# A change to a kernel

A Trainium2 kernel in raw Bass. Each change is traced through the code before it is run; then its result is given, and at the end why.

## The inputs

From the reference program:

~~~python
kernel_name = 'mk_gps_d1_gnn_r32_a1e355'
~~~

The reference program's inputs, by name, type and shape:

~~~text
x: float32 [3125, 256]
src: int32 [50000]
dst: int32 [50000]
edge_weight: float32 [50000]
L0_gnn_W: float32 [512, 256]
L0_gnn_b: float32 [256]
L0_mix_w_qkv: float32 [768, 256, 5]
L0_mix_bn_gamma: float32 [768]
L0_mix_bn_beta: float32 [768]
L0_mix_w_dw: float32 [768, 1, 5]
L0_mix_w_pw: float32 [768, 32, 1]
L0_mix_w_res: float32 [256, 512, 1]
L0_mix_b_res: float32 [256]
L0_ffn_Wr: float32 [256, 8]
L0_ffn_br: float32 [8]
L0_ffn_ln_g: float32 [8, 256]
L0_ffn_ln_b: float32 [8, 256]
L0_ffn_W1: float32 [8, 256, 1024]
L0_ffn_b1: float32 [8, 1024]
L0_ffn_W2: float32 [8, 1024, 256]
L0_ffn_b2: float32 [8, 256]
~~~

## The kernel

This version passes the check below. Parts that the changes do not touch are left out, as marked.

~~~python
from contextlib import ExitStack
import numpy as np
import concourse.bass as bass
from concourse import mybir
ALU = mybir.AluOpType
ACT = mybir.ActivationFunctionType
AX = mybir.AxisListType.X
F32 = mybir.dt.float32
BF16 = mybir.dt.bfloat16
F16 = mybir.dt.float16
I32 = mybir.dt.int32
I16 = mybir.dt.int16
ds = bass.ds
N, C, E = 3125, 256, 50000
T = 125
NT = N // T
EC = E // T
KC = 20
NK = EC // KC
GE = 32
NQ = GE
NF = 4
CODE = 0x1000
ROW = 0xFFF
TOP = 0x3000
LOW = 0x3FFF
EG = 8
BG = 128 // GE
KG = (KC * T + 2 * NT * (GE - 1)) // GE
assert NK * KC == EC and KG <= 128
GM = (EC * T + NT * (GE - 1)) // GE
EB = -(-GM // BG)
SB = -(-GM // EG)
EU = SB + NT - 1
EN = 2 * EU
UP = 228
RS = 8
RL = 3
BQ = 100
assert SB <= 2 * BQ and EU <= UP and UP % 12 == 0
SPARE = 2 * BQ * EG
MID = float(KG * GE // 2)
Q3 = 768
OC = Q3 // 128
NG = 16
TC = 500
NE, H = 8, 1024
TB = (2 * N + NE * 127) // 128
ZG = NE + 2
ZW = C + ZG
LA = [0, 3, 6, 9, 12, 13]
LN_ = 3
WIDE = 6
ROUND = 12582912.0
CEIL = 127.0 / 128 - 0.5 + 1.0 / 256
FLOOR = -0.5 + 1.0 / 256
SR = 8
YB = 5
AHEAD = 10
EARLY = 3
G0 = OC * 7
G1 = G0 + 9
GT = 16
GH = 6
SEG = NT + 3
def up(n):
    return (n - 1.0) / n - 0.5 + 0.5 / n
def down(n):
    return -0.5 + 0.5 / n
LN_EPS = 1e-5
MAXNORM = float(np.float32(1.0 - 1e-5))
REACH = float(np.arctanh(np.float64(MAXNORM)))
MIN_NORM = 1e-15
ATT_EPS = 1e-15
GR = 2 * RS
def need(eng, sem, count):
    if isinstance(count, int) and count <= 0:
        return
    eng.wait_ge(sem, count)
def over(eng, count, ring, body, ahead=0, peel=1):
    last = (count - ahead) // ring
    for t in range(min(peel * ring, count)):
        body(t, t % ring, t // ring)
    if last > peel:
        with eng.Fori(peel, last) as i:
            for s in range(ring):
                body(i * ring + s, s, i)
    for t in range(max(peel, last) * ring, count):
        body(t, t % ring, t // ring)
def tiles_to(k):
    return AHEAD + min((NT - AHEAD) * k // (NK - 1), NT - AHEAD)
def third(t):
    return (t + 1) // 3
def mark(seg):
    return G1 + (EU - GT - G1) * seg // SEG
def build(nc, io):
    with ExitStack() as ctx:
        def sb(name, shape, dt=F32):
            return ctx.enter_context(nc.sbuf_tensor(name, shape, dt))
        def sem(name):
            return ctx.enter_context(nc.semaphore(name))
        A = sb("arena_a", [128, OC * N])
        CC = sb("arena_c", [128, NT * C + 2 * N + GR * C])
        D = sb("arena_d", [128, 4 * H])
        ED = sb("arena_e", [128, 4 * H])
        X = sb("x", [128, NT, C])
# ... lines 107 to 112 left out
        def cutter(area):
            at = [0]
            def cut(n, dt=F32):
                a = area[:, at[0]:at[0] + n]
                at[0] += n
                return a if dt == F32 else a.bitcast(dt)
            return cut
        HC = A[:, :].rearrange("p (j n) -> p j n", j=OC)
        W1 = A[:, 0:NE * 2 * H].rearrange("p (e k h) -> p e k h", e=NE, k=2)
        b2s = A[:, NE * 2 * H:NE * 2 * H + NE * C].rearrange("p (e c) -> p e c", e=NE)
        ACC = CC[0:T, 2 * N:2 * N + NT * C].rearrange("p (t c) -> p t c", t=NT)
        S = CC[:, 0:2 * N]
        HT = S.rearrange("p (k n) -> p k n", k=2)
        R = CC[:, NT * C + 2 * N:]
# ... lines 127 to 145 left out
        mean_, var_ = [cut(NT)[0:T, :] for _ in range(2)]
# ... lines 147 to 250 left out
        xsb = [ED[:, 2880 + ZW * s:2880 + ZW * s + ZW] for s in range(4)]
# ... lines 252 to 255 left out
        lg, oh1, oh2, cand, t1, t2 = [cut(200)[0:T, :].rearrange("p (t e) -> p t e", t=NT) for _ in range(6)]
        cs, pos, logit0 = [cut(200)[0:T, :] for _ in range(3)]
        m1, m2, i1, i2, e21, den1 = [cut(NT)[0:T, :] for _ in range(6)]
        sl = cut(2 * NT)[0:T, :].rearrange("p (t c) -> p t c", t=NT)
        bexp, bend, adj8 = [cut(NE)[0:T, :] for _ in range(3)]
# ... lines 261 to 267 left out
        cut = cutter(bn)
        fetch, home = [cut(TB, I32) for _ in range(2)]
        lcol, ocol = [cut(TB) for _ in range(2)]
        gates = sb("gates", [128, ZG * NT])[0:T, :].rearrange("p (t e) -> p t e", t=NT)
        rz, zbias = gates[:, :, NE], gates[:, :, NE + 1]
        wcol = cut(4)
        pone, ppad = [cut(1) for _ in range(2)]
        expert_row = CC[:, NE * 8 * C:NE * 8 * C + TB].bitcast(I32)
        ps = ctx.enter_context(nc.psum_tensor("ps", [128, 8, 512], F32))
        psf = ps[:, :, :].rearrange("p b n -> p (b n)")
        def unit_sums(u):
            return ps[0:T, 6 + u % 2, 0:C]
# ... lines 280 to 285 left out
        dve_step, pool_step = sem("dve_step"), sem("pool_step")
        row_in = sem("row_in")
        row_out = sem("row_out")
        act_go = sem("act_go")
        mix_added, m_gb = sem("mixing_added"), sem("m_gb")
# ... lines 291 to 320 left out
        tok_slots = sem("token_slots_ready")
        z_out, g_ready, g_out = sem("z_stored"), sem("gates_ready"), sem("gates_stored")
        base_out = sem("out_base_stored")
        l_hot, l_own, l_tile, l_mm, l_idx = sem("list_hot"), sem("list_owner"), sem("list_tile"), sem("list_mm"), sem("list_indices")
        w1_in, w2_in, b_in = sem("w1_in"), sem("w2_in"), sem("b_in")
        xs_in = [sem(f"xs_in{k}") for k in range(4)]
        m_xt, m_xe, m_g1, m_ge, m_g2, m_y = [sem("m_" + n) for n in ("xt", "xe", "g1", "ge", "g2", "y")]
        m_w1, dve_go = sem("m_w1"), sem("dve_go")
        gate_w = sem("gate_weights_ready")
        m_bias = sem("m_bias_added")
        m_wc, m_xn = sem("m_wc"), sem("m_rows_normalised")
# ... lines 332 to 334 left out
        def _(sp):
# ... lines 336 to 371 left out
            def load_w2(e):
                sp.dma_start(W2[:, e, :, :], io["W2"][e]).then_inc(w2_in, 16)
            sp.wait_ge(u_rows, 1)
            left = {}
            for s in range(SB):
                d = s - (RS - RL)
                if d >= 0:
# ... lines 379 to 382 left out
                    sp.wait_ge(g_mm, sp.compute_val(left.pop(d) + 1))
                    sp.sem_inc(freed, 1)
                for b in range(2 * s, min(2 * s + 2, EB)):
                    sp.wait_ge(gth[b % GR], 16 * (b // GR + 1))
                sp.sem_inc(landed, 1)
            sp.wait_ge(mixed, 1)
            sp.wait_ge(g_mm, EU)
            for e in range(NE):
                sp.dma_start(W1[:, e, :, :], io["W1"][e]).then_inc(w1_in, 16)
            z_t = io["z_d"].rearrange("(p t) c -> p t c", p=T)
            for u in range(5):
                t = 5 * u
                sp.wait_ge(n_x, t + 5 - third(t + 4))
                sp.wait_ge(n_p, third(t + 4))
                sp.dma_start(z_t[0:112, t:t + 5, 0:C], X[0:112, t:t + 5, :]).then_inc(z_out, 16)
                sp.dma_start(z_t[112:T, t:t + 5, 0:C], X[112:T, t:t + 5, :]).then_inc(z_out, 16)
            for e in (7, 3, 4):
                load_w2(e)
            sp.wait_ge(g_ready, 1)
            sp.dma_start(z_t[0:112, :, C:ZW], gates[0:112, :, :]).then_inc(g_out, 16)
            sp.dma_start(z_t[112:T, :, C:ZW], gates[112:T, :, :]).then_inc(g_out, 16)
            sp.wait_ge(xs_in[0], 16)
            sp.wait_ge(xs_in[1], 16)
            for e in (5, 6):
                load_w2(e)
            sp.dma_start(b2s, io["b2"].partition_broadcast(128)).then_inc(b_in, 16)
            out_t = io["out"][0:N, :].rearrange("(p t) c -> p t c", p=T)
            for u in range(5):
                t = 5 * u
                sp.dma_start(out_t[0:112, t:t + 5, :], X[0:112, t:t + 5, :]).then_inc(base_out, 16)
                sp.dma_start(out_t[112:T, t:t + 5, :], X[112:T, t:t + 5, :]).then_inc(base_out, 16)
        @block.gpsimd
        def _(pool):
            P = nc.gpsimd
            count = [0]
            def chain(ins):
                count[0] += 1
                ins.then_inc(pool_step, 1)
                pool.wait_ge(pool_step, count[0])
# ... lines 422 to 459 left out
            chain(P.tensor_tensor(gcmp, gcmp, koff_k, ALU.mult))
            pool.sem_inc(e_offs, 1)
            P.iota(iota_u, [[1, UP]], base=0, channel_multiplier=0, allow_small_or_imprecise_dtypes=True).then_inc(pool_c, 1)
            for k in range(1, NK):
# ... lines 464 to 466 left out
            for k in range(NK):
                pool.wait_ge(e_stage, k + 1)
                pool.indirect_dma_start(io["rec_d"], bass.IndirectOffsetOnAxis(didx[:, k:k + 1], 0), stage[:, k, :], None).then_inc(e_scat, 16)
            pool.wait_ge(u_steps, 1)
            P.memset(bd, 0.0).then_inc(bd_zeroed, 1)
# ... lines 472 to 474 left out
            for b in range(EB):
# ... lines 476 to 479 left out
                at = (2 * (b // 2 // BQ) + b % 2) * BQ + b // 2 % BQ
                pool.indirect_dma_start(ring[:, b % GR, :], None, io["y_d"],
                                        bass.IndirectOffsetOnAxis(gix[:, at:at + 1], 0)).then_inc(gth[b % GR], 16)
            pool.wait_ge(g_acc, EU)
            pool.wait_ge(mixed, 1)
            for t in range(2, NT, 3):
                chain(P.tensor_scalar(ACC[:, t, :], ACC[:, t, :], 0.0, None, ALU.max))
                P.tensor_tensor(X[0:T, t, :], ACC[:, t, :], X[0:T, t, :], ALU.add).then_inc(n_p, 1)
            lift = [T, NT, NE]
            pool.wait_ge(gate_w, 1)
            P.tensor_tensor(lg, oh1, wgt1.unsqueeze(2).to_broadcast(lift), ALU.mult)
            chain(P.tensor_tensor(cand, oh2, wgt2.unsqueeze(2).to_broadcast(lift), ALU.mult))
            P.tensor_tensor(gates[:, :, 0:NE], lg, cand, ALU.add).then_inc(g_ready, 1)
            pool.wait_ge(l_idx, 1)
            pool.wait_ge(z_out, 32 * (NT // 5))
            pool.wait_ge(g_out, 32)
            def fetch_tokens(b):
                need(pool, m_xt, b - 3)
                need(pool, m_wc, b - 3)
                pool.indirect_dma_start(xsb[b % 4], None, io["z_d"],
                                        bass.IndirectOffsetOnAxis(fetch[:, b:b + 1], 0)).then_inc(xs_in[b % 4], 16)
            for b in range(3):
                fetch_tokens(b)
            for b in range(TB):
                if b + 3 < TB:
                    fetch_tokens(b + 3)
                pool.wait_ge(m_bias, b + 1)
                if b == 0:
                    pool.wait_ge(base_out, 32 * (NT // 5))
                need(pool, added, 16 * b)
                pool.indirect_dma_start(io["out"], bass.IndirectOffsetOnAxis(home[:, b:b + 1], 0), ysb[b % 2], None,
                                        compute_op=ALU.add, oob_is_err=True).then_inc(added, 16)
            pool.wait_ge(added, 16 * TB)
# ... lines 513 to 526 left out
            def turn(t):
                pe.wait_ge(hb_ready, t + 1)
                need(pe, tp_evac, t - 1)
                for k in range(2):
                    mm = nc.tensor.transpose(ps[:, 4 - 2 * (t % 2), 128 * k:128 * k + T],
                                             hb[t % 2][:, 128 * k:128 * k + 128], ident[0:T, 0:T])
                mm.then_inc(tp_done, 1)
            def nodes(t):
                pe.wait_ge(tp_evac, t + 1)
                need(pe, y_ready, t - 2)
                need(pe, acc_ready, t - 2)
                for k in range(2):
                    mm = nc.tensor.matmul(ps[0:T, 5 + t % 3, :], HT[:, k, T * t:T * t + T], gnn2[:, k, :], start=(k == 0), stop=(k == 1))
                mm.then_inc(y_mm, 1)
            def tile(t):
                if t + 1 < NT:
                    turn(t + 1)
                nodes(t)
# ... lines 545 to 616 left out
            def project(n):
                i, j = n // OC, n % OC
                w = min(TC, N - i * TC)
                need(pe, qk_act, n - OC + 1)
                for k in range(2):
                    mm = nc.tensor.matmul(ps[:, j, 0:w], wq[:, k, 128 * j:128 * j + 128], HT[:, k, i * TC:i * TC + w],
                                          start=(k == 0), stop=(k == 1))
                mm.then_inc(qk_mm, 1)
# ... lines 625 to 629 left out
            def channel_rows(t):
                pe.wait_ge(hc_ready, OC)
                pe.wait_ge(qk_act, OC * 7)
                need(pe, a_h, t)
                for j in range(OC):
                    mm = nc.tensor.transpose(psf[0:T, 128 * j:128 * j + 128], HC[:, j, T * t:T * t + T], ident)
                mm.then_inc(p_h, 1)
            def channel_sums(t):
                pe.wait_ge(bd_ready, 1)
                need(pe, a_s, t)
                for j in range(OC):
                    mm = nc.tensor.matmul(psf[0:T, 1024 + 128 * j:1152 + 128 * j], HC[:, j, T * t:T * t + T], bd[:, j, :],
                                          start=True, stop=True)
                mm.then_inc(p_s, 1)
            def mix_transpose(t):
                pe.wait_ge(v_at, 5 * (t + 1))
                need(pe, a_oT, t)
                for k in range(4):
                    mm = nc.tensor.transpose(ps[:, 4, 128 * k:128 * k + T], o[t % 2][:, 128 * k:128 * k + 128], ident[0:T, 0:T])
                mm.then_inc(p_tr, 1)
            def mix_out(t):
                pe.wait_ge(a_oT, t + 1)
                need(pe, a_out, t)
                for k in range(4):
                    mm = nc.tensor.matmul(ps[0:T, 5, 0:C], oT[t % 2][:, k, :], wres[:, k, :],
                                          start=(k == 0), stop=(k == 3))
                mm.then_inc(p_ft, 1)
# ... lines 657 to 678 left out
            def logits(t):
                pe.wait_ge(z_T, t + 1)
                for k in range(2):
                    mm = nc.tensor.matmul(ps[0:T, 7, NE * t:NE * (t + WIDE)], zT[t % 2][:, k, :],
                                          Wr[:, k, :].unsqueeze(1).to_broadcast([128, WIDE, NE]), start=(k == 0), stop=(k == 1))
                mm.then_inc(z_lg, 1)
            def token_transposes(t):
                if t % 3 == 2:
                    pe.wait_ge(n_p, third(t))
                else:
                    pe.wait_ge(n_x, t + 1 - third(t))
                need(pe, z_T, t - 1)
                for k in range(2):
                    mm = nc.tensor.transpose(ps[:, t % 2, 128 * k:128 * k + T], X[0:T, t, 128 * k:128 * k + 128], ident[0:T, 0:T])
                mm.then_inc(z_tr, 1)
# ... lines 694 to 715 left out
            def ex_x(b, s, r):
                need(pe, m_xn, b + 1)
                need(pe, m_xe, 2 * b)
                for k in range(2):
                    mm = nc.tensor.transpose(ps[:, 6, 128 * k:128 * k + 128], xsb[s][:, 128 * k:128 * k + 128], ident)
                mm.then_inc(m_xt, 1)
            def ex_1(b, s):
                need(pe, m_xe, 2 * (b + 1))
                need(pe, m_w1, b + 1)
                need(pe, m_ge, b - 1)
                for j in range(8):
                    for k in range(2):
                        mm = nc.tensor.matmul(psf[:, 1024 * s + 128 * j:1024 * s + 128 * j + 128],
                                              W1b[s][:, k, 128 * j:128 * j + 128], xeT[s][:, k, :],
                                              start=(k == 0), stop=(k == 1))
                mm.then_inc(m_g1, 1)
            def ex_2(b, s, e):
                need(pe, m_ge, b + 1)
                need(pe, m_y, b - 1)
                out = ps[:, 4 + s, 0:C]
                for k in range(8):
                    mm = nc.tensor.matmul(out, gel[s][:, 128 * k:128 * k + 128], W2[:, ds(e, 1), k, :], start=(k == 0), stop=(k == 7))
                mm.then_inc(m_g2, 1)
            def expert_of(b):
                return pe.value_load(expert_row[0:1, ds(b, 1)], min_val=0, max_val=NE - 1)
            ex_x(0, 0, 0)
            def experts(b, s, r):
                ex_1(b, s % 2)
                if not isinstance(b, int) or b + 1 < TB:
                    ex_x(b + 1, (s + 1) % 4, r + (s + 1) // 4)
                if isinstance(b, int) and b == 1:
                    pe.wait_ge(w2_in, 16 * NE)
                if not isinstance(b, int) or b >= 1:
                    ex_2(b - 1, (s + 1) % 2, expert_of(b - 1))
# ... lines 750 to 752 left out
        def _(act):
# ... lines 754 to 756 left out
            act.wait_ge(row_in, 1)
            nc.scalar.activation(nrm, tmpa, ACT.Sqrt).then_inc(row_out, 1)
            act.wait_ge(row_in, 2)
            nc.scalar.activation(tmpb, tmpa, ACT.Sqrt).then_inc(row_out, 1)
            act.wait_ge(row_in, 3)
            nc.scalar.activation(tmpc, tmpa, ACT.Ln).then_inc(row_out, 1)
            act.wait_ge(ln_ready, 1)
            def make_h(t):
                need(act, tp_done, t - 1)
                nc.scalar.activation(hb[t % 2], X[0:T, t, :], ACT.Identity, bias=hbias[:, t:t + 1],
                                     scale=scl[:, t:t + 1]).then_inc(hb_ready, 1)
            def turn_out(t):
                if t == 5:
                    act.wait_ge(filled, 16)
                act.wait_ge(tp_done, t + 1)
                nc.scalar.activation(HT[:, :, T * t:T * t + T],
                                     ps[:, 4 - 2 * (t % 2), 0:256].rearrange("p (k n) -> p k n", k=2)[:, :, 0:T],
                                     ACT.Copy).then_inc(tp_evac, 1)
            def nodes_out(t):
                act.wait_ge(y_mm, t + 1)
                need(act, y_out[t % YB], 16 * (t // YB))
                nc.scalar.activation(ybuf[t % YB], ps[0:T, 5 + t % 3, C:2 * C], ACT.Copy, scale=rs1[:, t:t + 1]).then_inc(y_ready, 1)
                nc.scalar.activation(ACC[:, t, :], ps[0:T, 5 + t % 3, 0:C], ACT.Copy, scale=rs1[:, t:t + 1]).then_inc(acc_ready, 1)
            def tile(t):
                if t + 2 < NT:
                    make_h(t + 2)
                if t + 1 < NT:
                    turn_out(t + 1)
                nodes_out(t)
            def stage_out(k):
                act.wait_ge(e_mm, k + 1)
                nc.scalar.activation(stage[:, k, :].rearrange("p (e f) -> p f e", f=NF),
                                     ps[:, k % 2, 0:NF * NQ].rearrange("p (f q) -> p f q", f=NF), ACT.Copy).then_inc(e_stage, 1)
# ... lines 790 to 794 left out
            def carry_out(k):
                act.wait_ge(e_left, k + 1)
                nc.scalar.activation(carry[k % 2].rearrange("p (f e) -> p f e", f=NF),
                                     ps[0:NT, 3, 0:NF * NQ].rearrange("p (e f) -> p f e", f=NF), ACT.Copy).then_inc(e_carry, 1)
# ... lines 799 to 809 left out
            def select(b):
                if b >= EN:
                    return
                act.wait_ge(hot_ready, b // 8 + 1)
                need(act, g_mm, (b - SR) // 2 + 1)
                nc.scalar.activation(sel[b % SR], hot[b // 8 % 2][:, :, b % 8], ACT.Copy, scale=wcols[:, b:b + 1]).then_inc(selm, 1)
            def project_out(n):
                i, j = n // OC, n % OC
                w = min(TC, N - i * TC)
                act.wait_ge(qk_mm, n + 1)
                nc.scalar.activation(HC[:, j, i * TC:i * TC + w], ps[:, j, 0:w], ACT.Copy).then_inc(qk_act, 1)
            AH = 6
# ... lines 822 to 827 left out
            act.wait_ge(row_in, 4)
            nc.scalar.activation(bnt, bnt, ACT.Sqrt).then_inc(row_out, 1)
            act.wait_ge(bn_ready, 1)
            for j in range(OC):
# ... lines 832 to 835 left out
            def rows_out(t):
                act.wait_ge(p_h, t + 1)
                need(act, v_at, 5 * (t - 1))
                h = psf[0:T, 0:Q3]
                nc.scalar.activation(ab[t % 2][:, 0:Q3], h, ACT.Copy)
                need(act, a_s, t)
                nc.scalar.activation(squares, h, ACT.Square, accum_out=sq_h[:, t:t + 1]).then_inc(a_h, 1)
            def sums_out(t):
                act.wait_ge(p_s, t + 1)
                s2 = psf[0:T, 1024:1024 + Q3]
                v_out = ab[t % 2][:, Q3:].rearrange("p (g c) -> p g c", g=8)
                v_in = s2.rearrange("p (g c) -> p g c", g=8)
                nc.scalar.activation(v_out[:, :, 0:64], v_in[:, :, 0:64], ACT.Relu)
                nc.scalar.activation(v_out[:, :, 64:96], v_in[:, :, 64:96], ACT.Copy)
                act.wait_ge(a_h, t + 1)
                nc.scalar.activation(squares, s2, ACT.Square, accum_out=sq_s[:, t:t + 1]).then_inc(a_s, 1)
                act.wait_ge(a_s, t + 1)
                nc.scalar.activation(root[:, t:t + 1], sq_h[:, t:t + 1], ACT.Sqrt, bias=sq_s[:, t:t + 1]).then_inc(a_root, 1)
            def denominators(t):
                act.wait_ge(v_eps, t + 1)
                nc.scalar.activation(den[t % 2].rearrange("p (g c) -> p g c", g=NG),
                                     ab[t % 2].rearrange("p (g c) -> p g c", g=NG)[:, :, 64:96], ACT.Identity,
                                     bias=epsc[:, t:t + 1]).then_inc(a_den, 1)
            def mix_copy(t):
                act.wait_ge(p_tr, t + 1)
                need(act, p_ft, t - 1)
                nc.scalar.activation(oT[t % 2], ps[:, 4, :].rearrange("p (k n) -> p k n", k=4)[:, :, 0:T], ACT.Copy).then_inc(a_oT, 1)
                need(act, a_sq, t)
                nc.scalar.activation(osq, o[t % 2], ACT.Square, accum_out=o2[:, t:t + 1]).then_inc(a_sq, 1)
            def mix_store(t):
                act.wait_ge(p_ft, t + 1)
                nc.scalar.activation(HC[0:T, 0:4, T * t:T * t + C // 4],
                                     ps[0:T, 5, 0:C].rearrange("p (q c) -> p q c", q=4), ACT.Copy).then_inc(a_out, 1)
# ... lines 869 to 889 left out
            act.wait_ge(a_sq, NT)
            nc.scalar.activation(tmpa, o2, ACT.Sqrt).then_inc(row_out, 1)
            for t in range(NT):
                if t % 4 == 3:
# ... lines 894 to 901 left out
            act.wait_ge(f2_ready, NT)
            nc.scalar.activation(tmpa, f2, ACT.Sqrt).then_inc(row_out, 1)
            act.wait_ge(row_in, 5)
            nc.scalar.activation(tmpb, tmpa, ACT.Tanh).then_inc(row_out, 1)
            for b in range(2 * (EU - GT + GH) + AH, EN):
                select(b)
            for t in range(NT):
                act.wait_ge(z_tr, t + 1)
                need(act, z_lg, t - 1)
                nc.scalar.activation(zT[t % 2], ps[:, t % 2, 0:256].rearrange("p (k n) -> p k n", k=2)[:, :, 0:T], ACT.Copy).then_inc(z_T, 1)
                if t == NT - 2:
                    act.wait_ge(row_in, 6)
                    nc.scalar.activation(tmpb, tmpa, ACT.Sqrt).then_inc(row_out, 1)
            act.wait_ge(row_in, 7)
            nc.scalar.activation(tmpb, tmpa, ACT.Sqrt).then_inc(row_out, 1)
            act.wait_ge(row_in, 8)
            nc.scalar.activation(e21, e21, ACT.Exp).then_inc(row_out, 1)
            for g in range(len(LA) - 1):
                n = LA[g + 1] - LA[g]
                act.wait_ge(l_hot, g + 1)
                nc.scalar.activation(owner[g % 2][:, 0:n, 1, :, :], owner[g % 2][:, 0:n, 0, :, :], ACT.Copy, scale=pone[0:T, :]).then_inc(l_own, 1)
            def gelu(b, s, r):
                need(act, m_g1, b + 1)
                need(act, m_gb, 3 * (b + 1))
                need(act, m_g2, b - 1)
                for j in range(8):
                    ins = nc.scalar.activation(gel[s % 2][:, 128 * j:128 * j + 128],
                                               psf[:, 1024 * (s % 2) + 128 * j:1024 * (s % 2) + 128 * j + 128], ACT.Gelu,
                                               bias=b1c[s % 2][:, j:j + 1])
                ins.then_inc(m_ge, 1)
                if not isinstance(b, int) or b >= 1:
                    y_copy(b - 1, (s + 3) % 4)
            def y_copy(b, s):
                need(act, m_g2, b + 1)
                need(act, m_wc, b + 1)
                need(act, added, 16 * (b - 1))
                nc.scalar.activation(ysb[s % 2], ps[:, 4 + s % 2, 0:C], ACT.Copy, scale=wcol[:, s:s + 1]).then_inc(m_y, 1)
# ... lines 939 to 941 left out
        def _(v):
            V = nc.vector
            count = [0]
            def chain(ins):
                count[0] += 1
                ins.then_inc(dve_step, 1)
                v.wait_ge(dve_step, count[0])
# ... lines 949 to 982 left out
            def layer_aggr():
                chain(V.tensor_tensor(tmpa, stats[:, :, 2], stats[:, :, 5], ALU.add))
                V.tensor_tensor(mean_, stats[:, :, 1], stats[:, :, 4], ALU.add)
                chain(V.tensor_tensor(tmpb, stats[:, :, 1], stats[:, :, 4], ALU.subtract))
                chain(V.scalar_tensor_tensor(tmpb, tmpb, 0.25, tmpb, ALU.mult, ALU.mult))
                chain(V.tensor_scalar(mean_, mean_, 0.5, None, ALU.mult))
                chain(V.scalar_tensor_tensor(var_, tmpa, 1.0 / C, tmpb, ALU.mult, ALU.add))
            layer_aggr()
            chain(V.tensor_scalar(tmpa, var_, LN_EPS, None, ALU.add))
            v.sem_inc(row_in, 1)
            tk = "p (t k) -> p t k"
            kt = "p (k t) -> p k t"
            v.wait_ge(e_cnt, 1)
            V.tensor_copy(tot_b, ps[0:T, 0, 0:NT * NK]).then_inc(e_totb, 1)
            v.wait_ge(row_out, 1)
            chain(V.reciprocal(rstd, nrm))
            chain(V.tensor_tensor(tmpa, var_, rstd, ALU.mult))
            V.scalar_tensor_tensor(tmpa, tmpa, float(C), rstd, ALU.mult, ALU.mult).then_inc(row_in, 1)
# ... lines 1001 to 1004 left out
            gcum_k, gfirst_k = gcum.rearrange(kt, k=NK), gfirst.rearrange(kt, k=NK)
            v.wait_ge(row_out, 2)
            chain(V.tensor_scalar(nrm, tmpb, MIN_NORM, None, ALU.max))
            chain(V.tensor_scalar(tmpb, nrm, MAXNORM, None, ALU.min))
            V.tensor_scalar(cc_, tmpb, -1.0, 1.0, ALU.mult, ALU.add)
            chain(V.tensor_scalar(tmpa, tmpb, 1.0, None, ALU.add))
            chain(V.reciprocal(cc_, cc_))
            V.tensor_tensor(tmpa, tmpa, cc_, ALU.mult).then_inc(row_in, 1)
            chain(V.tensor_tensor(sq_h, tmpb, tmpb, ALU.mult))
            chain(V.tensor_scalar(sq_s, sq_h, 0.2, 1.0 / 3, ALU.mult, ALU.add))
            chain(V.tensor_tensor(sq_s, sq_s, sq_h, ALU.mult))
            chain(V.tensor_scalar(sq_s, sq_s, 1.0, None, ALU.add))
            chain(V.reciprocal(nrm, nrm))
            v.wait_ge(row_out, 3)
            chain(V.scalar_tensor_tensor(s1, tmpc, 0.5, nrm, ALU.mult, ALU.mult))
            chain(V.tensor_tensor(sq_s, sq_s, s1, ALU.subtract))
# ... lines 1021 to 1023 left out
            chain(V.tensor_tensor(scl, rstd, s1, ALU.mult))
            V.reciprocal(rs1, s1)
            V.scalar_tensor_tensor(hbias, mean_, -1.0, scl, ALU.mult, ALU.mult).then_inc(ln_ready, 1)
            below, before_ = in_tile, delta
            V.tensor_scalar(ng, gcum2, 1.0 / GE, up(GE), ALU.mult, ALU.add)
# ... lines 1029 to 1036 left out
            chain(V.scalar_tensor_tensor(ebase, ps[0:T, 1, 0:NT * NK], -MID, koff[0:T, :], ALU.add, ALU.add))
            v.sem_inc(e_groups, 1)
            for u in range(5):
                V.tensor_tensor(prod[:, 5 * u:5 * u + 5, :, :], member[:, 5 * u:5 * u + 5, :, :],
# ... lines 1041 to 1045 left out
            chain(V.tensor_tensor(nblk, bcum, nblk, ALU.subtract))
            v.sem_inc(e_small, 1)
            chain(V.tensor_tensor(ng_t[:, :, 0:NK - 1], ng_t[:, :, 0:NK - 1], below_t[:, :, 1:NK], ALU.subtract))
            last_k = below[:, 0:(NK - 1) * NT].rearrange("p (k t) -> p k t", t=NT)
# ... lines 1050 to 1056 left out
            def slots(lo, hi):
                cols = slice(KC * lo, KC * hi)
                chain(V.tensor_scalar(pa.rearrange("p (k c) -> p k c", k=NK)[:, lo:hi, :],
                                      ps[0:T, 3, 0:EC].rearrange("p (c k) -> p k c", c=KC)[:, lo:hi, :], MID, None, ALU.add))
                chain(V.tensor_scalar(pb[:, cols], pa[:, cols], 1.0 / GE, down(GE), ALU.mult, ALU.add))
                chain(V.tensor_scalar(e_p[:, cols], pb[:, cols], ROUND, -ROUND, ALU.add, ALU.add))
                chain(V.scalar_tensor_tensor(e_q[:, cols], e_p[:, cols], -float(GE), pa[:, cols], ALU.mult, ALU.add))
# ... lines 1064 to 1127 left out
            HB = NT // 2
            def bias(lo, hi):
                V.tensor_tensor(ACC[:, lo:hi, :], ACC[:, lo:hi, :], bg[0:T, :].unsqueeze(1).to_broadcast([T, hi - lo, C]),
                                ALU.add).then_inc(acc_init, 1)
# ... lines 1132 to 1141 left out
            def unpack(f):
                raw = ps[:, (1, 2, 5, 6)[f], 0:2 * UP].bitcast(I16).rearrange("p (n h) -> p n h", h=2)[:, :, 1]
                return V.tensor_scalar(code[f], raw, -float(CODE), 0.0, ALU.add, ALU.max)
# ... lines 1145 to 1156 left out
            def hots(n):
                if 8 * n >= EN:
                    return
                need(v, selm, min(8 * (n - 1), EN))
                V.tensor_tensor(hot[n % 2], rowb[:, 8 * n:8 * n + 8].unsqueeze(1).to_broadcast([128, T, 8]), iota_g,
                                ALU.is_equal).then_inc(hot_ready, 1)
# ... lines 1163 to 1167 left out
            def digits(u):
                if u % 4 or u >= EU:
                    return
                packed = v.value_load(trow[0:1, u // 4:u // 4 + 1], min_val=0, max_val=32 ** 4 - 1)
                for i in range(min(4, EU - u)):
                    rows[u + i] = v.compute_val((packed >> 5 * i) & 31)
            def add_sums(u):
# ... lines 1175 to 1181 left out
                need(v, g_acc, u)
                V.tensor_tensor(part, part, unit_sums(u), ALU.add).then_inc(g_acc, 1)
                digits(u + 1)
                if u % 4 == 1:
                    hots(u // 4 + 2)
            def project_stats(n):
                i, j = n // OC, n % OC
                w = min(TC, N - i * TC)
                v.wait_ge(qk_act, n + 1)
                V.bn_stats(bst[:, j, i, :], HC[:, j, i * TC:i * TC + w]).then_inc(qk_dve, 1)
# ... lines 1192 to 1206 left out
            V.tensor_scalar(bnt, bmv[:, :, 1], 1e-5, None, ALU.add).then_inc(row_in, 1)
            v.wait_ge(row_out, 4)
            chain(V.reciprocal(bna, bnt))
            chain(V.tensor_tensor(bna, bna, gamma, ALU.mult))
# ... lines 1211 to 1214 left out
            def shrink(t):
                v.wait_ge(a_root, t + 1)
                V.tensor_scalar(epsc[:, t:t + 1], root[:, t:t + 1], ATT_EPS / REACH, ATT_EPS, ALU.mult, ALU.max).then_inc(v_eps, 1)
            def grouped(a):
                return a.rearrange("p (g c) -> p g c", g=NG)
            def key_sums(t):
                v.wait_ge(a_s, t + 1)
                need(v, v_at, 5 * t)
                V.tensor_reduce(ksum, grouped(ab[t % 2])[:, :, 32:64], AX, ALU.add).then_inc(v_at, 1)
            def inverses(t):
                v.wait_ge(a_den, t + 1)
                V.reciprocal(rden, den[t % 2]).then_inc(v_at, 1)
            def values(t):
                v.wait_ge(v_at, 5 * t + 2)
                V.tensor_tensor(grouped(vr), grouped(rden), grouped(ab[t % 2])[:, :, 64:96], ALU.mult).then_inc(v_at, 1)
            def queries(t):
                v.wait_ge(v_at, 5 * t + 3)
                V.tensor_tensor(grouped(rden), grouped(vr), grouped(ab[t % 2])[:, :, 0:32], ALU.mult).then_inc(v_at, 1)
            def products(t):
                v.wait_ge(v_at, 5 * t + 4)
                need(v, p_tr, t - 1)
                need(v, a_sq, t - 1)
                V.tensor_tensor(grouped(o[t % 2]), grouped(rden), ksum.unsqueeze(2).to_broadcast([T, NG, 32]), ALU.mult).then_inc(v_at, 1)
# ... lines 1238 to 1260 left out
            v.wait_ge(v_eps, NT)
            chain(V.reciprocal(cc_, epsc))
            chain(V.tensor_scalar(cc_, cc_, ATT_EPS, None, ALU.mult))
            v.wait_ge(row_out, 5)
            chain(V.tensor_tensor(cc_, cc_, cc_, ALU.mult))
            chain(V.tensor_tensor(tmpa, tmpa, cc_, ALU.mult))
            chain(V.tensor_scalar(tmpa, tmpa, MIN_NORM, None, ALU.max))
            chain(V.reciprocal(tmpa, tmpa))
            chain(V.tensor_scalar(tmpa, tmpa, REACH, 1.0, ALU.mult, ALU.min))
            chain(V.tensor_tensor(cc_, cc_, tmpa, ALU.mult))
# ... lines 1271 to 1277 left out
            done = EU - GT + GH
            v.wait_ge(row_out, 6)
            V.tensor_scalar(tmpa, tmpa, MIN_NORM, None, ALU.max).then_inc(row_in, 1)
            add_sums(done)
            v.wait_ge(row_out, 7)
            v.wait_ge(row_in, 5)
            chain(V.reciprocal(tmpa, tmpa))
            chain(V.tensor_scalar(tmpb, tmpb, MAXNORM, None, ALU.min))
            chain(V.tensor_tensor(tmpb, tmpb, tmpa, ALU.mult))
# ... lines 1287 to 1293 left out
            v.wait_ge(mix_added, NT)
            v.sem_inc(mixed, 1)
            for u in range(done + 1 + GH, EU):
                add_sums(u)
            v.wait_ge(g_acc, EU)
            def row_stats(t):
                if t % 3 == 2:
                    v.wait_ge(n_p, third(t))
                else:
                    v.wait_ge(n_x, t + 1 - third(t))
                V.bn_stats(stats[:, t, :], X[0:T, t, :]).then_inc(n_v, 1)
# ... lines 1305 to 1323 left out
            chain(V.tensor_scalar(ppad, pcol, float(N + NT), None, ALU.add))
            v.wait_ge(row_out, 8)
            chain(V.reciprocal(rstd, tmpb))
            chain(V.tensor_tensor(tmpa, var_, rstd, ALU.mult))
            chain(V.tensor_tensor(tmpa, tmpa, rstd, ALU.mult))
            V.tensor_scalar(tmpa, tmpa, LN_EPS, None, ALU.add).then_inc(row_in, 1)
            lift = [T, NT, NE]
            part = logit0.rearrange("p (t e) -> p t e", t=NT)
            v.wait_ge(z_lg, 1)
            chain(V.tensor_tensor(part, mean_.unsqueeze(2).to_broadcast(lift),
                                  ps[0:T, 3, 0:NE].unsqueeze(1).to_broadcast(lift), ALU.mult))
            chain(V.tensor_tensor(part, part, rstd.unsqueeze(2).to_broadcast(lift), ALU.mult))
            chain(V.tensor_tensor(part, br[0:T, :].unsqueeze(1).to_broadcast(lift), part, ALU.subtract))
            v.wait_ge(z_lg, NT)
            chain(V.tensor_tensor(lg, ps[0:T, 7, 0:NT * NE].rearrange("p (t e) -> p t e", t=NT), rstd.unsqueeze(2).to_broadcast(lift), ALU.mult))
            chain(V.tensor_tensor(lg, lg, part, ALU.add))
            eidx = iota[0:T, 0:NE].unsqueeze(1).to_broadcast(lift)
            eneg = emin.unsqueeze(1).to_broadcast(lift)
            def best(values, m, idx, hot):
                chain(V.tensor_reduce(m, values, AX, ALU.max))
                chain(V.tensor_tensor(t1, values, m.unsqueeze(2).to_broadcast(lift), ALU.is_equal))
                chain(V.scalar_tensor_tensor(t1, t1, -100.0, eidx, ALU.mult, ALU.add))
                chain(V.tensor_reduce(idx, t1, AX, ALU.min))
                chain(V.tensor_tensor(hot, eneg, idx.unsqueeze(2).to_broadcast(lift), ALU.is_equal))
            best(lg, m1, i1, oh1)
            chain(V.scalar_tensor_tensor(cand, oh1, -3e38, lg, ALU.mult, ALU.add))
            best(cand, m2, i2, oh2)
            V.tensor_tensor(msum_b.rearrange("p (e t) -> p t e", e=NE), oh1, oh2, ALU.add).then_inc(routed, 1)
            V.tensor_tensor(e21, m2, m1, ALU.subtract).then_inc(row_in, 1)
            v.wait_ge(row_out, 9)
            chain(V.reciprocal(rz, tmpb))
            chain(V.tensor_tensor(rz, rz, rstd, ALU.mult))
            chain(V.scalar_tensor_tensor(zbias, mean_, -1.0, rz, ALU.mult, ALU.mult))
            cs3, pos3 = [a.rearrange("p (e t) -> p e t", e=NE) for a in (cs, pos)]
            v.wait_ge(prefixed, 1)
            chain(V.tensor_tensor_scan(cs, wrap, ps[0:T, 1, 0:200], 0.0, ALU.mult, ALU.add))
            chain(V.tensor_scalar(bexp, cs3[:, :, NT - 1], 1.0 / 128, CEIL, ALU.mult, ALU.add))
            chain(V.tensor_scalar(bexp, bexp, ROUND, -ROUND, ALU.add, ALU.add))
            chain(V.tensor_tensor_scan(bend, bexp, bexp, 0.0, ALU.add, ALU.max))
            v.wait_ge(prefixed, 2)
            V.tensor_tensor(pos, cs, ps[0:T, 0, 0:200], ALU.subtract)
            chain(V.tensor_tensor(adj8, bend, bexp, ALU.subtract))
            chain(V.scalar_tensor_tensor(cand, adj8.unsqueeze(1).to_broadcast(lift), 128.0, pos.rearrange("p (e t) -> p t e", e=NE),
                                         ALU.mult, ALU.add))
            V.tensor_tensor(t1, cand, oh1, ALU.mult)
            chain(V.tensor_tensor(t2, cand, oh2, ALU.mult))
            V.tensor_reduce(sl[:, :, 0], t1, AX, ALU.add)
            chain(V.tensor_reduce(sl[:, :, 1], t2, AX, ALU.add))
            chain(V.tensor_scalar(slot_f, slot_b, 1.0 / 128, FLOOR, ALU.mult, ALU.add))
            chain(V.tensor_scalar(slot_q[:, 0:2 * NT], slot_f, ROUND, -ROUND, ALU.add, ALU.add))
            chain(V.scalar_tensor_tensor(slot_p[:, 0:2 * NT], slot_q[:, 0:2 * NT], -128.0, slot_b, ALU.mult, ALU.add))
            def columns(a, g):
                n = LA[g + 1] - LA[g]
                return a[:, 4 * LA[g]:4 * LA[g + 1]].rearrange("p (a c) -> p a c", c=4).unsqueeze(2), n
            def slot_lists(g):
                need(v, l_mm, g - 1)
                sp_, n = columns(slot_p, g)
                V.tensor_tensor(lists[g % 2][:, 0:n, :, :], sp_.to_broadcast([T, n, 128, 4]),
                                iota_4.unsqueeze(1).to_broadcast([T, n, 128, 4]), ALU.is_equal)
                sq_, n = columns(slot_q, g)
                V.tensor_tensor(owner[g % 2][:, 0:n, 0, :, :], sq_.to_broadcast([T, n, TB, 4]),
                                iota_4[:, 0:TB, :].unsqueeze(1).to_broadcast([T, n, TB, 4]), ALU.is_equal).then_inc(l_hot, 1)
            def slot_tiles(g):
                v.wait_ge(l_hot, g + 1)
                tb_, n = columns(tile_b, g)
                V.tensor_tensor(owner[g % 2][:, 0:n, 2, :, :], owner[g % 2][:, 0:n, 0, :, :], tb_.to_broadcast([T, n, TB, 4]),
                                ALU.mult).then_inc(l_tile, 1)
            def gate_columns():
                v.wait_ge(row_out, 10)
                chain(V.tensor_scalar(den1, e21, 1.0, None, ALU.add))
                chain(V.reciprocal(wgt1, den1))
                V.tensor_tensor(wgt2, wgt1, e21, ALU.mult).then_inc(gate_w, 1)
            def block_experts():
                chain(V.tensor_tensor(bcmp, iota[0:1, 0:TB].unsqueeze(2).to_broadcast([1, TB, NE]),
                                      bend[0:1, :].unsqueeze(1).to_broadcast([1, TB, NE]), ALU.is_ge))
                chain(V.tensor_reduce(brow, bcmp, AX, ALU.add))
                chain(V.tensor_scalar(expert_row[0:1, :], brow, NE - 1.0, None, ALU.min))
                v.sem_inc(tok_slots, 1)
            for g in range(len(LA) - 1):
                slot_lists(g)
                slot_tiles(g)
                if g == 0:
                    gate_columns()
                if g == 2:
                    block_experts()
            v.wait_ge(l_mm, len(LA) - 1)
            chain(V.tensor_copy(ocol, ps[:, 2, 0:TB]))
            chain(V.scalar_tensor_tensor(lcol, ocol, float(NT), ps[:, 2, TB:2 * TB], ALU.mult, ALU.add))
            chain(V.tensor_scalar(ocol, ocol, 0.0, ppad, ALU.is_equal, ALU.mult))
            V.tensor_scalar(fetch, lcol, -float(NT), 0.0, ALU.add, ALU.max)
            V.scalar_tensor_tensor(home, lcol, -float(NT), ocol, ALU.add, ALU.add).then_inc(l_idx, 1)
            def expert_in(b, s, first=False):
                h = s % 2
                e = v.value_load(expert_row[0:1, ds(b, 1)], min_val=0, max_val=NE - 1)
                need(v, m_g1, b - 1)
                need(v, m_ge, b - 1)
                need(v, m_xe, 2 * b)
                v.sem_inc(dve_go, 1)
                V.tensor_copy(W1b[h], W1[:, ds(e, 1), :, :].rearrange("p e k h -> p (e k) h")).then_inc(m_w1, 1)
                V.tensor_copy(gcol, lng[:, :, ds(e, 1)].rearrange("p k e -> p (k e)")).then_inc(m_gb, 1)
                V.tensor_copy(bcol, lnb[:, :, ds(e, 1)].rearrange("p k e -> p (k e)")).then_inc(m_gb, 1)
                V.tensor_copy(b1c[h], b1T[:, :, ds(e, 1)].rearrange("p k e -> p (k e)")).then_inc(m_gb, 1)
                if first:
                    normalise(0, 0)
                need(v, m_xt, b + 1)
                need(v, m_gb, 3 * (b + 1))
                for k in range(2):
                    V.tensor_scalar(xeT[h][:, k, :], ps[:, 6, 128 * k:128 * k + 128], gcol[:, k:k + 1],
                                    bcol[:, k:k + 1], ALU.mult, ALU.add).then_inc(m_xe, 1)
                need(v, m_y, b - 3)
                V.tensor_copy(wcol[:, s:s + 1], xsb[s][:, C:C + NE][:, ds(e, 1)]).then_inc(m_wc, 1)
            def add_bias(b, s):
                e = v.value_load(expert_row[0:1, ds(b, 1)], min_val=0, max_val=NE - 1)
                need(v, m_y, b + 1)
                V.scalar_tensor_tensor(ysb[s % 2], b2s[:, ds(e, 1), :].rearrange("p e c -> p (e c)"), wcol[:, s:s + 1], ysb[s % 2],
                                       ALU.mult, ALU.add).then_inc(m_bias, 1)
            def normalise(s, r):
                v.wait_ge(xs_in[s], 16 * (r + 1))
                V.tensor_scalar(xsb[s][:, 0:C], xsb[s][:, 0:C], xsb[s][:, C + NE:C + NE + 1], xsb[s][:, C + NE + 1:ZW],
                                ALU.mult, ALU.add).then_inc(m_xn, 1)
            v.wait_ge(tok_slots, 1)
            v.wait_ge(w1_in, 16 * NE)
            expert_in(0, 0, first=True)
            normalise(1, 0)
            def expert_v(b, s, r):
                if not isinstance(b, int) or b + 1 < TB:
                    expert_in(b + 1, (s + 1) % 4)
                if not isinstance(b, int) or b + 2 < TB:
                    normalise((s + 2) % 4, r + (s + 2) // 4)
                if isinstance(b, int) and b == 1:
                    v.wait_ge(b_in, 16)
                if not isinstance(b, int) or b >= 1:
                    add_bias(b - 1, (s + 3) % 4)
            over(v, TB, 4, expert_v, ahead=2)
            add_bias(TB - 1, (TB - 1) % 4)
INPUTS = ["x", "src", "dst", "edge_weight", "gnn_W", "gnn_b", "w_qT", "bn_gamma", "bn_beta", "w_dw", "w_pwT",
          "w_resT", "b_res", "Wr", "br", "ln_gT", "ln_bT", "W1", "b1T", "W2", "b2"]
def kernel(x, src, dst, edge_weight, L0_gnn_W, L0_gnn_b, L0_mix_w_qkv, L0_mix_bn_gamma, L0_mix_bn_beta,
# ... lines 1462 to 1465 left out
    def by_chunk(a):
        return np.asarray(a).reshape(OC, 128).T
    values = [x, src, dst, edge_weight, L0_gnn_W, L0_gnn_b, np.asarray(L0_mix_w_qkv)[:, :, 2].T,
              by_chunk(L0_mix_bn_gamma), by_chunk(L0_mix_bn_beta), by_chunk(np.asarray(L0_mix_w_dw)[:, 0, 2]), np.asarray(L0_mix_w_pw)[:, :, 0].T,
              np.asarray(L0_mix_w_res)[:, :, 0].T, L0_mix_b_res, L0_ffn_Wr, L0_ffn_br,
              np.asarray(L0_ffn_ln_g).T, np.asarray(L0_ffn_ln_b).T, np.asarray(L0_ffn_W1).reshape(NE, 2, 128, H).transpose(0, 2, 1, 3),
              np.asarray(L0_ffn_b1).reshape(NE, 8, 128).transpose(2, 1, 0), np.asarray(L0_ffn_W2).reshape(NE, 8, 128, C).transpose(0, 2, 1, 3), L0_ffn_b2]
    nc = bacc.Bacc("TRN2", target_bir_lowering=False, num_devices=1)
    arrays, io = {}, {}
    for name, value in zip(INPUTS, values):
        a = np.ascontiguousarray(value)
        arrays["in_" + name] = a
        io[name] = nc.dram_tensor("in_" + name, a.shape, mybir.dt.from_np(a.dtype), kind="ExternalInput").ap()
    io["out"] = nc.dram_tensor("out", (N + 128, C), F32, kind="ExternalOutput").ap()
    io["y_d"] = nc.dram_tensor("y_d", (N, C), F32, kind="Internal").ap()
    io["rec_d"] = nc.dram_tensor("rec_d", (SPARE + NK * 128, GE * NF), BF16, kind="Internal").ap()
    io["z_d"] = nc.dram_tensor("z_d", (N, ZW), F32, kind="Internal").ap()
    build(nc, io)
    return run_bass_kernel_spmd(nc, [arrays], core_ids=[0]).results[0]["out"][0:N]
~~~

## The check

Each version is built for the chip and then run in the instruction-level simulator with its race detector on. The run must end, and the outputs must be finite and agree with the reference within bounds. A version can fail by a data race, a semaphore race, a deadlock, NaN or inf, wrong values, a read of memory that it has not written, or a refusal by the build. The simulator fills memory that was never written with NaN and refuses most reads of bytes that still belong to an earlier tile.

## Change 1, to the kernel above

~~~diff
--- before.py
+++ after.py
@@ -394,15 +394,12 @@
                 t = 5 * u
                 sp.wait_ge(n_x, t + 5 - third(t + 4))
                 sp.wait_ge(n_p, third(t + 4))
-                sp.dma_start(z_t[0:112, t:t + 5, 0:C], X[0:112, t:t + 5, :]).then_inc(z_out, 16)
-                sp.dma_start(z_t[112:T, t:t + 5, 0:C], X[112:T, t:t + 5, :]).then_inc(z_out, 16)
+                sp.dma_start(z_t[0:112, t:t + 5, :], X[0:112, t:t + 5, :]).then_inc(z_out, 16)
+                sp.dma_start(z_t[112:T, t:t + 5, :], X[112:T, t:t + 5, :]).then_inc(z_out, 16)
             for e in (7, 3, 4):
                 load_w2(e)
-            sp.wait_ge(g_ready, 1)
-            sp.dma_start(z_t[0:112, :, C:ZW], gates[0:112, :, :]).then_inc(g_out, 16)
-            sp.dma_start(z_t[112:T, :, C:ZW], gates[112:T, :, :]).then_inc(g_out, 16)
-            sp.wait_ge(xs_in[0], 16)
-            sp.wait_ge(xs_in[1], 16)
+            sp.wait_ge(xs_in[0], 32)
+            sp.wait_ge(xs_in[1], 32)
             for e in (5, 6):
                 load_w2(e)
             sp.dma_start(b2s, io["b2"].partition_broadcast(128)).then_inc(b_in, 16)
@@ -492,11 +489,13 @@
             P.tensor_tensor(gates[:, :, 0:NE], lg, cand, ALU.add).then_inc(g_ready, 1)
             pool.wait_ge(l_idx, 1)
             pool.wait_ge(z_out, 32 * (NT // 5))
-            pool.wait_ge(g_out, 32)
+            pool.wait_ge(g_out, 16)
             def fetch_tokens(b):
                 need(pool, m_xt, b - 3)
                 need(pool, m_wc, b - 3)
-                pool.indirect_dma_start(xsb[b % 4], None, io["z_d"],
+                pool.indirect_dma_start(xsb[b % 4][:, 0:C], None, io["z_d"],
+                                        bass.IndirectOffsetOnAxis(fetch[:, b:b + 1], 0)).then_inc(xs_in[b % 4], 16)
+                pool.indirect_dma_start(xsb[b % 4][:, C:ZW], None, io["gate_d"],
                                         bass.IndirectOffsetOnAxis(fetch[:, b:b + 1], 0)).then_inc(xs_in[b % 4], 16)
             for b in range(3):
                 fetch_tokens(b)
@@ -920,6 +919,9 @@
                 n = LA[g + 1] - LA[g]
                 act.wait_ge(l_hot, g + 1)
                 nc.scalar.activation(owner[g % 2][:, 0:n, 1, :, :], owner[g % 2][:, 0:n, 0, :, :], ACT.Copy, scale=pone[0:T, :]).then_inc(l_own, 1)
+                if g == 0:
+                    act.wait_ge(g_ready, 1)
+                    act.dma_start(io["gate_d"].rearrange("(p t) e -> p t e", p=T), gates).then_inc(g_out, 16)
             def gelu(b, s, r):
                 need(act, m_g1, b + 1)
                 need(act, m_gb, 3 * (b + 1))
@@ -1353,7 +1355,12 @@
             v.wait_ge(row_out, 9)
             chain(V.reciprocal(rz, tmpb))
             chain(V.tensor_tensor(rz, rz, rstd, ALU.mult))
-            chain(V.scalar_tensor_tensor(zbias, mean_, -1.0, rz, ALU.mult, ALU.mult))
+            V.scalar_tensor_tensor(zbias, mean_, -1.0, rz, ALU.mult, ALU.mult)
+            v.wait_ge(row_out, 10)
+            chain(V.tensor_scalar(den1, e21, 1.0, None, ALU.add))
+            chain(V.reciprocal(wgt1, den1))
+            chain(V.tensor_tensor(wgt2, wgt1, e21, ALU.mult))
+            v.sem_inc(gate_w, 1)
             cs3, pos3 = [a.rearrange("p (e t) -> p e t", e=NE) for a in (cs, pos)]
             v.wait_ge(prefixed, 1)
             chain(V.tensor_tensor_scan(cs, wrap, ps[0:T, 1, 0:200], 0.0, ALU.mult, ALU.add))
@@ -1363,10 +1370,10 @@
             v.wait_ge(prefixed, 2)
             V.tensor_tensor(pos, cs, ps[0:T, 0, 0:200], ALU.subtract)
             chain(V.tensor_tensor(adj8, bend, bexp, ALU.subtract))
-            chain(V.scalar_tensor_tensor(cand, adj8.unsqueeze(1).to_broadcast(lift), 128.0, pos.rearrange("p (e t) -> p t e", e=NE),
+            chain(V.scalar_tensor_tensor(part, adj8.unsqueeze(1).to_broadcast(lift), 128.0, pos.rearrange("p (e t) -> p t e", e=NE),
                                          ALU.mult, ALU.add))
-            V.tensor_tensor(t1, cand, oh1, ALU.mult)
-            chain(V.tensor_tensor(t2, cand, oh2, ALU.mult))
+            V.tensor_tensor(t1, part, oh1, ALU.mult)
+            chain(V.tensor_tensor(t2, part, oh2, ALU.mult))
             V.tensor_reduce(sl[:, :, 0], t1, AX, ALU.add)
             chain(V.tensor_reduce(sl[:, :, 1], t2, AX, ALU.add))
             chain(V.tensor_scalar(slot_f, slot_b, 1.0 / 128, FLOOR, ALU.mult, ALU.add))
@@ -1388,11 +1395,6 @@
                 tb_, n = columns(tile_b, g)
                 V.tensor_tensor(owner[g % 2][:, 0:n, 2, :, :], owner[g % 2][:, 0:n, 0, :, :], tb_.to_broadcast([T, n, TB, 4]),
                                 ALU.mult).then_inc(l_tile, 1)
-            def gate_columns():
-                v.wait_ge(row_out, 10)
-                chain(V.tensor_scalar(den1, e21, 1.0, None, ALU.add))
-                chain(V.reciprocal(wgt1, den1))
-                V.tensor_tensor(wgt2, wgt1, e21, ALU.mult).then_inc(gate_w, 1)
             def block_experts():
                 chain(V.tensor_tensor(bcmp, iota[0:1, 0:TB].unsqueeze(2).to_broadcast([1, TB, NE]),
                                       bend[0:1, :].unsqueeze(1).to_broadcast([1, TB, NE]), ALU.is_ge))
@@ -1402,16 +1404,13 @@
             for g in range(len(LA) - 1):
                 slot_lists(g)
                 slot_tiles(g)
-                if g == 0:
-                    gate_columns()
-                if g == 2:
-                    block_experts()
             v.wait_ge(l_mm, len(LA) - 1)
             chain(V.tensor_copy(ocol, ps[:, 2, 0:TB]))
             chain(V.scalar_tensor_tensor(lcol, ocol, float(NT), ps[:, 2, TB:2 * TB], ALU.mult, ALU.add))
             chain(V.tensor_scalar(ocol, ocol, 0.0, ppad, ALU.is_equal, ALU.mult))
             V.tensor_scalar(fetch, lcol, -float(NT), 0.0, ALU.add, ALU.max)
             V.scalar_tensor_tensor(home, lcol, -float(NT), ocol, ALU.add, ALU.add).then_inc(l_idx, 1)
+            block_experts()
             def expert_in(b, s, first=False):
                 h = s % 2
                 e = v.value_load(expert_row[0:1, ds(b, 1)], min_val=0, max_val=NE - 1)
@@ -1438,7 +1437,7 @@
                 V.scalar_tensor_tensor(ysb[s % 2], b2s[:, ds(e, 1), :].rearrange("p e c -> p (e c)"), wcol[:, s:s + 1], ysb[s % 2],
                                        ALU.mult, ALU.add).then_inc(m_bias, 1)
             def normalise(s, r):
-                v.wait_ge(xs_in[s], 16 * (r + 1))
+                v.wait_ge(xs_in[s], 32 * (r + 1))
                 V.tensor_scalar(xsb[s][:, 0:C], xsb[s][:, 0:C], xsb[s][:, C + NE:C + NE + 1], xsb[s][:, C + NE + 1:ZW],
                                 ALU.mult, ALU.add).then_inc(m_xn, 1)
             v.wait_ge(tok_slots, 1)
@@ -1479,6 +1478,7 @@
     io["out"] = nc.dram_tensor("out", (N + 128, C), F32, kind="ExternalOutput").ap()
     io["y_d"] = nc.dram_tensor("y_d", (N, C), F32, kind="Internal").ap()
     io["rec_d"] = nc.dram_tensor("rec_d", (SPARE + NK * 128, GE * NF), BF16, kind="Internal").ap()
-    io["z_d"] = nc.dram_tensor("z_d", (N, ZW), F32, kind="Internal").ap()
+    io["z_d"] = nc.dram_tensor("z_d", (N, C), F32, kind="Internal").ap()
+    io["gate_d"] = nc.dram_tensor("gate_d", (N, ZG), F32, kind="Internal").ap()
     build(nc, io)
     return run_bass_kernel_spmd(nc, [arrays], core_ids=[0]).results[0]["out"][0:N]
~~~

### Trace

1. The hunks, in order.
 - SP: `z_t` stores now fill whole C-wide rows (`z_out`). The `g_ready` wait and the two gate stores leave. The `xs_in[0]` and `xs_in[1]` waits go from 16 to 32.
 - Pool: `g_out` wait is 16. `fetch_tokens` issues two gathers per block, `xsb[..][:, 0:C]` from `z_d` and `[:, C:ZW]` from `gate_d`.
 - ACT: after `l_own` for g = 0, waits `g_ready` and stores `gates` to `gate_d`, `g_out` += 16.
 - DVE: `zbias` loses its chain. The den1/wgt1/wgt2 work moves ahead of `prefixed`, with `gate_w` by `sem_inc`.
 - DVE: slot positions go into `part`, not `cand`.
 - DVE: `gate_columns` is removed. `block_experts` moves from g == 2 to after `l_idx`.
 - DVE: `normalise` waits `32 * (r + 1)`.
 - DRAM: `z_d` is (N, C), new `gate_d` is (N, ZG).

2. Shapes. ZG = NE + 2 = 10, ZW = 266. `z_t[0:112, t:t + 5, :]` is [112, 5, 256], as is its X slice; the tail is [13, 5, 256]. `gate_d` has N = 3125 = 125 * 25 rows, so "(p t) e -> p t e" gives [125, 25, 10], the shape of `gates` with T = 125, NT = 25. The gathers move 256 and 10 floats into 256 and 10 columns. No cast, so an ACT-issued plain DMA is legal by the Trainium skill's DMA page. Both gathers stay on GpSimd, where indirect DMA belongs.

3. Who writes `gate_d` and `z_d` before the first gather? Five trips of two stores give `z_out` 160, and Pool waits `32 * (NT // 5)` = 160. The single ACT store gives `g_out` 16, and Pool waits 16. All N rows and all 10 columns are stored. Indices in `fetch` are clamped at 0 from below and name the same tokens as before; both tables have N rows.

4. Are all of `gates` written before the ACT store? Columns 0..7 come from the Pool op that increments `g_ready`. Column 8 (`rz`) is chained. Column 9 (`zbias`) carries no increment. It is followed on the same DVE queue by `chain(V.tensor_scalar(den1...))`, two more chains, then `v.sem_inc(gate_w, 1)`. The sem_inc is a sequencer op, and the skill's PSUM page warns that one on its own is no completion signal. Here it stands after a wait on `dve_step` for `wgt2`. DVE is strict FIFO, and the skill's DVE page says the next op starts only after the pipe empties except when unheld, so completion of an earlier op needs support. Three later ops lie behind `zbias`, each waited on to completion, and the datapath is one in-order pipe. The kernel also hands `fetch` to Pool through the increment on the later `home`, the same form. `zbias` reads `rz` after its chain. No gap is found here.

5. Can the wait for row_out 10 hang? ACT increments of `row_out`: nrm, tmpb, Ln (3), bnt (4), o2 (5), f2 (6), Tanh (7), the Sqrt at t == 23 (8), the Sqrt after row_in 7 (9), Exp (10). Exp waits `row_in` 8, which the `e21` subtract gives before this point on DVE. ACT has nothing between 9 and 10 that needs `prefixed`. So DVE passes, and `e21` is read after Exp.

6. Can ACT's `g_ready` wait hang? `g_ready` needs Pool, Pool needs `gate_w` 1, DVE raises that before `prefixed`, hence before `l_hot` 1. ACT has already posted `l_own` 1 when it stops. Pool's earlier loop needs `g_acc`, `mixed` and no list semaphore. No cycle. DVE going to `slot_lists(2)` needs `l_mm` 1, which the first `l_own` permits.

7. Pool now runs its gate products while DVE works on slots. Pool writes `lg`, `cand` and `gates[:, :, 0:NE]`, and reads `oh1`, `oh2`, `wgt1`, `wgt2`. DVE meanwhile writes cs, bexp, bend, pos, adj8, `part`, t1, t2, sl. The old `cand` write would have collided; the new lines use `part`. Both `V.tensor_tensor(t1, part, oh1...)` and the t2 line follow. No DVE read of `cand` or `lg` remains after the second `best`, and those are chained before `gate_w`.

8. Is `part` free? It is `logit0`, a separate cut of 200. Its last reader is `chain(V.tensor_tensor(lg, lg, part, ALU.add))`. The write views it as [T, NT, NE], the same as `cand`. `pos` was unchained, but `adj8` was chained between, as before. Values are unchanged.

9. Gather counts. Block 0 puts 32 on `xs_in[0]`, block 4 another 32. `normalise(0, 0)` waits 32, and the fourth round waits 32(r+1). Could block 4's increments stand in for a missing half of block 0? `fetch_tokens(4)` waits `m_xt` 1 and `m_wc` 1. `m_xt` 1 needs `m_xn` 1, which follows the wait for 32. So both halves have landed. A middle trip, b = 20 on slot 0, needs `m_xt` 17, behind block 16's normalise at 160. Last block 55, slot 3: r = 13, wait 448 = 14 * 32, and slot 3 gets 14 blocks. Two DMAs in flight share a semaphore, which the skill warns about for intermediate values; only the full sum is used.

10. Slot reuse of columns C:ZW. Readers are `normalise` (before `m_xn`) and the `wcol` copy (`m_wc`). Fetch b waits for `m_xt`, which needs `m_xn`, and for `m_wc` to reach b - 3, covering block b - 4. Closed for both gathers.

11. SP's changed waits. `xs_in[0]` ≥ 32 follows Pool's `g_out` wait, so `g_ready` remains implied there. `load_w2` for 7, 3, 4 already preceded the removed wait. W2 5 and 6, and b2s, remain behind `l_idx` through the gathers.

12. The moved `block_experts`. It reads `bend` and `iota`, writes `bcmp`, `brow`, `expert_row`, now after `l_idx`, so Pool's gathers into ED[2880:3944] and then SP's W2 and b2s loads can run beside it. `expert_row` is CC columns 16384..16439; W2 of 8 * 2048 = 16384 columns ends before that if it starts CC, and xsb is in another arena. `bend` is in the printed cuts; the base of that cutter, and of `bcmp` and `brow`, is in left-out lines. Printed cuts total 1200 + 600 + 150 + 50 + 24 = 2024 columns, below 2880 if they start ED. An overlap cannot be shown.

13. Readers of `expert_row`. DVE waits `tok_slots` 1 after the chained write. PE's `expert_of(0)` comes at b = 1, after `ex_1(0)` needing `m_w1` 1, which DVE posts after the wait. A PE wait on `tok_slots` placed among the list matmuls would now hang; that part is not printed, and nothing printed calls for one there.

14. Weighing. No printed fault is found. The riskiest new access is `block_experts` running beside the gathers and weight loads; its `expert_row` is closed by the column ranges and `v.wait_ge(tok_slots, 1)`, its scratch rests on unseen placement. Pool's early `cand` write is closed by the `part` lines. The forecast is a pass, with a data race as the remaining risk.

Verdict before the run: it passes the check (chance of passing: 80 in 100).

### Result

The version passed the check. It also gave the right result on a Trainium2 chip.

## Why change 1 passed

A near version failed with a data race:

~~~text
RaceCondition: Single-core race (core 0)
WRITE(arena_e) without proper synchronization with prior op READ(arena_e) which is Pool instruction #490, but this WRITE is only synchronized with Pool instructions through #487.
Prior Instruction I-4357 :  PL TensorTensor wait:S[pool_step]>=15 out=[dt.float32@gates_set:[[250, 125], [10, 25], [1, 8]]] in=[dt.float32@arena_e_set:[[4096, 125], [1, 200]], dt.float32@arena_e_set+600:[[4096, 125], [1, 200]]] op=AluOpType.add  update:S[gates_ready]++1
[cut]
~~~

From that version to this one:

~~~diff
--- before.py
+++ after.py
@@ -1371,8 +1371,8 @@
             V.tensor_tensor(pos, cs, ps[0:T, 0, 0:200], ALU.subtract)
             chain(V.tensor_tensor(adj8, bend, bexp, ALU.subtract))
-            chain(V.scalar_tensor_tensor(cand, adj8.unsqueeze(1).to_broadcast(lift), 128.0, pos.rearrange("p (e t) -> p t e", e=NE),
+            chain(V.scalar_tensor_tensor(part, adj8.unsqueeze(1).to_broadcast(lift), 128.0, pos.rearrange("p (e t) -> p t e", e=NE),
                                          ALU.mult, ALU.add))
-            V.tensor_tensor(t1, cand, oh1, ALU.mult)
-            chain(V.tensor_tensor(t2, cand, oh2, ALU.mult))
+            V.tensor_tensor(t1, part, oh1, ALU.mult)
+            chain(V.tensor_tensor(t2, part, oh2, ALU.mult))
             V.tensor_reduce(sl[:, :, 0], t1, AX, ALU.add)
             chain(V.tensor_reduce(sl[:, :, 1], t2, AX, ALU.add))
~~~

The rule comes from the message and the code: a DVE write must be ordered after Pool's earlier read of the same bytes. `gate_w` is now raised before `prefixed`, so Pool's gate products run while DVE works out slot positions. Pool writes `lg` and `cand`, then reads both in the add that increments `g_ready`.

DVE has no printed wait on `g_ready`. The changed line therefore writes `part`, a view of `logit0`, whose last earlier reader is `chain(V.tensor_tensor(lg, lg, part, ALU.add))`. No printed Pool line touches it.

The near version kept `cand` there. Its message names the prior op as the Pool add into `gates_set`, reading `arena_e_set` at offsets 0 and +600. With `lg, oh1, oh2, cand` cut at 200 columns each, those are `lg` and `cand`. The writing instruction is cut from the message; it is the `scalar_tensor_tensor` into `cand`, since the versions differ only there and in its two readers, and the version without that write passed. DVE was ordered only through Pool #487, not through the reading #490.

In the kernel before the change `cand` was safe: `gate_columns` ran after `slot_lists(0)`, so `gate_w` followed DVE's write and its chained reads.

The trace in hindsight. The forecast was right. Step 7 decided it: "The old `cand` write would have collided; the new lines use `part`", and step 8 showed `part` free. The recounts hold: 160 for `z_out`, 56 blocks, 448 for the last wait, 2024 columns of cuts. Step 12 left the base of the cuts open ("if they start ED"); the message puts `lg` at offset 0 of `arena_e`. Placement of `bcmp` and `brow`, and PE's list matmuls in steps 6 and 13, rested on left-out lines; the passing run settles these for the simulator, and the chip run gave the right result. Step 14 ranked `block_experts` above `cand`, where the near version broke.

To carry over. When a semaphore that releases another engine is raised earlier, list the scratch that engine writes and reads, and check every write of those names, and every read of the names it writes, by the raising engine between the new place and the old one.
